# A change to a kernel

A Trainium2 kernel in Tile for eight cores. Each change is traced through the code before it is run; then its result is given, and at the end why.

## The inputs

From the reference program:

~~~python
kernel_name = 'mk_seq_preln_d1_jaxref_r8_f2696e'
_drawn_inputs = setup_float32
def setup_float32(seed: int=0):
    np.random.seed(seed)
    _w = jnp.asarray
    def _L0_attn_setup():
        import jax, jax.numpy as jnp
        import numpy as np
        NUM_HEADS = 16
        HIDDEN = 128
        HEAD = HIDDEN // NUM_HEADS
        key = jax.random.key(0)
        k1, k2 = jax.random.split(key)
        embeddings = jax.random.normal(k1, (4, 256, HIDDEN), dtype=jnp.float32)
        w_qkv = jax.random.normal(k2, (HIDDEN, 3 * HIDDEN), dtype=jnp.float32) * (1.0 / np.sqrt(HIDDEN))
        return {'embeddings': embeddings, 'w_qkv': w_qkv}
    _L0_attn_in = _L0_attn_setup()
    def _L0_ffn_setup():
        import jax, jax.numpy as jnp
        import numpy as np
        EPS = 1e-09
        key = jax.random.key(0)
        k1, k2, k3, k4 = jax.random.split(key, 4)
        B, T, H, D, E = (2, 256, 128, 128, 8)
        x = jax.random.normal(k1, (B, T, H), dtype=jnp.float32)
        gate_w = jax.random.normal(k2, (E, H), dtype=jnp.float32) * 0.02
        gate_up_proj = jax.random.normal(k3, (E, H, 2 * D), dtype=jnp.float32) * 0.02
        down_proj = jax.random.normal(k4, (E, D, H), dtype=jnp.float32) * 0.02
        return {'x': x, 'gate_w': gate_w, 'gate_up_proj': gate_up_proj, 'down_proj': down_proj}
    _L0_ffn_in = _L0_ffn_setup()
    _d = {'L0_attn_embeddings': _L0_attn_in['embeddings'], 'L0_attn_w_qkv': _L0_attn_in['w_qkv'], 'L0_ffn_gate_w': _L0_ffn_in['gate_w'], 'L0_ffn_gate_up_proj': _L0_ffn_in['gate_up_proj'], 'L0_ffn_down_proj': _L0_ffn_in['down_proj']}
    _x0 = _d['L0_attn_embeddings']
    _d['L0_attn_embeddings'] = jax.random.normal(jax.random.fold_in(jax.random.key(0), 1), (16, 512, 128), dtype=_x0.dtype)
    del _x0
    return _d
def setup_float32(seed=0):
    import zlib
    import numpy as np
    out = dict(_drawn_inputs(seed))
    spreads = {}
    factors = {'L0_ffn_gate_w': 8.0, 'L0_ffn_gate_up_proj': 8.0, 'L0_ffn_down_proj': 8.0}
    for name, (base, spread) in spreads.items():
        noise = np.random.default_rng([zlib.crc32(name.encode()), seed]).standard_normal(out[name].shape)
        drawn = base * np.exp(spread * noise) if base else spread * noise
        out[name] = jnp.asarray(drawn.astype(out[name].dtype))
    for name, factor in factors.items():
        out[name] = (out[name] * factor).astype(out[name].dtype)
    return out
def setup_inputs():
    return {k: jnp.asarray(v).astype(jnp.bfloat16) for k, v in setup_float32(0).items()}
~~~

## The kernel

This version passes the check below.

~~~python
import math
import concourse.bass as bass
from concourse import mybir
from concourse.masks import make_identity
F32 = mybir.dt.float32
BF16 = mybir.dt.bfloat16
ACT = mybir.ActivationFunctionType
ALU = mybir.AluOpType
AX = mybir.AxisListType
ENG = mybir.EngineType
NCORE = 8
H = 16
D = 8
HID = 128
NE = 8
SCALE = 1.0 / math.sqrt(128.0)
GROUPS = [list(range(8))]
F2MAX = 40.0
EPS = 1e-9
BLOCKS = [(0, 0, 2), (0, 2, 2), (1, 0, 2), (1, 2, 1), (1, 3, 1)]
def input_shard_spec():
    return {"L0_attn_embeddings": (("core_a", "core_b", "hbm"), None, None)}
def kernel(tc, ins, outs):
    nc = tc.nc
    x_d = ins["L0_attn_embeddings"]
    w_d = ins["L0_attn_w_qkv"]
    gw_d = ins["L0_ffn_gate_w"]
    gu_d = ins["L0_ffn_gate_up_proj"]
    dp_d = ins["L0_ffn_down_proj"]
    out_d = outs[0]
    PSUM = bass.MemoryType.PSUM
    DRAM = bass.MemoryType.DRAM
    with (
        tc.tile_pool(name="const", bufs=1) as cp,
        tc.tile_pool(name="work", bufs=2) as wp,
        tc.tile_pool(name="pt", bufs=5) as pp,
        tc.tile_pool(name="dr", bufs=2, space=DRAM) as drp,
        tc.tile_pool(name="ps_s", bufs=2, space=PSUM) as ps_s,
        tc.tile_pool(name="ps_f", bufs=2, space=PSUM) as ps_f,
        tc.tile_pool(name="ps_o", bufs=1, space=PSUM) as ps_o,
        tc.tile_pool(name="ps_m", bufs=1, space=PSUM) as ps_m,
    ):
        x_sb = cp.tile([128, 2, 4, HID], BF16, name="x_sb")
        xr = x_d.rearrange("b (p t) h -> p b t h", t=4)
        nc.sync.dma_start(out=x_sb[:, 0], in_=xr[:, 0])
        w_sb = cp.tile([128, 384], BF16, name="w_sb")
        nc.scalar.dma_start(out=w_sb[:], in_=w_d[:, :])
        nc.sync.dma_start(out=x_sb[:, 1], in_=xr[:, 1])
        gw_sb = cp.tile([NE, HID], BF16, name="gw_sb")
        nc.sync.dma_start(out=gw_sb[:], in_=gw_d[:, :])
        gu_sb = cp.tile([128, NE, 256], BF16, name="gu_sb")
        nc.sync.dma_start(out=gu_sb[:], in_=gu_d.rearrange("e h q -> h e q"))
        dp_sb = cp.tile([128, NE, HID], BF16, name="dp_sb")
        nc.sync.dma_start(out=dp_sb[:], in_=dp_d.rearrange("e q h -> q e h"))
        warm = cp.tile([128, 512], BF16, name="warm")
        epsb = cp.tile([128, 1], F32, name="epsb")
        epsq = cp.tile([128, 1], F32, name="epsq")
        thr = cp.tile([1, 1], F32, name="thr")
        nhalf = cp.tile([128, 8], F32, name="nhalf")
        vaug = cp.tile([128, 2, 4, H, 9], BF16, name="vaug")
        vsafe = cp.tile([128, 2, 4, H, 9], BF16, name="vsafe")
        idb = cp.tile([128, 128], BF16, name="idb")
        idf = cp.tile([128, 128], F32, name="idf")
        mask = cp.tile([128, H], F32, name="mask")
        bd = cp.tile([128, H, D], F32, name="bd")
        xres = cp.tile([128, 2, 4, HID], F32, name="xres")
        nc.vector.memset(warm[:], 0.0)
        nc.vector.memset(epsb[:], 1e-5)
        nc.vector.memset(thr[:], -F2MAX)
        nc.vector.memset(nhalf[:], -0.5)
        nc.vector.memset(vaug[:, :, :, :, 8:9], 1.0)
        def head_select(t, pat):
            nc.gpsimd.memset(t, 1.0)
            nc.gpsimd.affine_select(
                out=t, in_=t, compare_op=ALU.is_ge, fill=0.0, base=0,
                pattern=[[-8, H]] + pat, channel_multiplier=1,
            )
            nc.gpsimd.affine_select(
                out=t, in_=t, compare_op=ALU.is_ge, fill=0.0, base=7,
                pattern=[[8, H]] + pat, channel_multiplier=-1,
            )
        head_select(mask[:], [])
        head_select(bd[:], [[0, D]])
        make_identity(nc, idb[:])
        nc.gpsimd.tensor_copy(xres[:, 0], x_sb[:, 0])
        nc.gpsimd.tensor_copy(xres[:, 1], x_sb[:, 1])
        kT = [cp.tile([128, 512], BF16, name=f"kT{b}") for b in range(2)]
        qT = [cp.tile([128, 512], BF16, name=f"qT{b}") for b in range(2)]
        qm = [[cp.tile([128, 512], BF16, name=f"qm{b}_{h}") for h in range(H)] for b in range(2)]
        xnT = [cp.tile([128, 512], BF16, name=f"xnT{b}") for b in range(2)]
        gwT = cp.tile([128, NE], F32, name="gwT")
        def warm_pe(n):
            for _ in range(n):
                wps = ps_s.tile([128, 512], F32, name="wps", tag="s")
                nc.tensor.matmul(wps[:], warm[:, 0:128], warm[:], start=True, stop=True)
        def guard_gram():
            gp = ps_f.tile([128, 2, 128], F32, name="gp", tag="f")
            for i in range(2):
                wi = w_sb[:, i * 128 : (i + 1) * 128]
                nc.tensor.matmul(gp[:, i], wi, wi, start=True, stop=True)
            g0 = wp.tile([128, 128], F32, name="g0")
            nc.scalar.copy(g0[:], gp[:, 0])
            return gp, g0
        def guard_norms(gp, g0):
            g1 = wp.tile([128, 128], F32, name="g1")
            nc.vector.tensor_tensor(out=g1[:], in0=g0[:], in1=gp[:, 1], op=ALU.mult)
            g2 = wp.tile([128, 128], F32, name="g2")
            gr = wp.tile([128, 1], F32, name="gr")
            nc.vector.scalar_tensor_tensor(
                out=g2[:], in0=g1[:], scalar=1.0, in1=bd[:].rearrange("p h d -> p (h d)"),
                op0=ALU.mult, op1=ALU.mult, accum_out=gr[:],
            )
            fp = ps_f.tile([1, H], F32, name="fp", tag="f")
            nc.tensor.matmul(fp[:], gr[:], mask[:], start=True, stop=True)
            return fp
        def guard_flag(fp):
            scr = wp.tile([1, H], F32, name="scr")
            flag = wp.tile([1, 1], F32, name="flag")
            nc.scalar.activation(scr[:], fp[:], ACT.Relu, bias=thr[:], accum_out=flag[:])
            return flag
        def safe_attention():
            sp = wp
            xnTs = cp.tile([128, 2, 512], BF16, name="xnTs")
            kTs = cp.tile([128, 2, 512], BF16, name="kTs")
            qTs = cp.tile([128, 2, 512], BF16, name="qTs")
            att = cp.tile([128, 2, 4, HID], F32, name="att")
            nc.gpsimd.memset(vsafe[:], 1.0)
            for b in range(2):
                for t in range(4):
                    xt = x_sb[:, b, t, :]
                    junk = sp.tile([128, HID], F32, name="junk")
                    xc = sp.tile([128, HID], F32, name="xc")
                    nm = sp.tile([128, 1], F32, name="nm")
                    var = sp.tile([128, 1], F32, name="var")
                    xn = sp.tile([128, HID], BF16, name="xns")
                    nc.scalar.activation(junk[:], xt, ACT.Copy, scale=-1.0 / HID, accum_out=nm[:])
                    nc.scalar.activation(xc[:], xt, ACT.Identity, bias=nm[:])
                    nc.scalar.activation(
                        junk[:], xc[:], ACT.Square, scale=1.0 / math.sqrt(HID), accum_out=var[:]
                    )
                    nc.gpsimd.tensor_scalar(var[:], var[:], 1e-5, None, op0=ALU.add)
                    nc.gpsimd.tensor_tensor(out=var[:], in0=var[:], in1=nhalf[:, 0:1], op=ALU.pow)
                    nc.gpsimd.tensor_scalar(xn[:], xc[:], var[:, 0:1], None, op0=ALU.mult)
                    tp = ps_m.tile([128, 128], BF16, name="tps", tag="m")
                    nc.tensor.transpose(tp[:], xn[:], idb[:])
                    nc.scalar.copy(xnTs[:, b, t * 128 : (t + 1) * 128], tp[:])
                for dst, c0 in ((qTs, 0), (kTs, 128)):
                    pr = ps_f.tile([128, 512], F32, name="prs", tag="f")
                    nc.tensor.matmul(
                        pr[:], w_sb[:, c0 : c0 + 128], xnTs[:, b, :], start=True, stop=True
                    )
                    nc.scalar.copy(dst[:, b, :], pr[:])
                vp = ps_f.tile([128, 4, H, D], F32, name="vps", tag="f")
                for t in range(4):
                    nc.tensor.matmul(
                        vp[:, t], xnTs[:, b, t * 128 : (t + 1) * 128], w_sb[:, 256:384],
                        start=True, stop=True,
                    )
                nc.scalar.copy(vsafe[:, b, :, :, 0:8], vp[:])
            with tc.For_i(0, H, 1) as h:
                for b in range(2):
                    qh = sp.tile([128, 512], BF16, name="qhs")
                    mh = sp.tile([128, 1], F32, name="mhs")
                    vh = sp.tile([128, 4, 9], BF16, name="vhs")
                    oh = sp.tile([128, 4, D], F32, name="ohs")
                    nc.gpsimd.tensor_copy(mh[:], mask[:, bass.ds(h, 1)])
                    nc.gpsimd.tensor_copy(vh[:], vsafe[:, b, :, bass.ds(h, 1), :])
                    nc.gpsimd.tensor_scalar(qh[:], qTs[:, b, :], mh[:, 0:1], None, op0=ALU.mult)
                    for t in range(4):
                        s_ps = ps_f.tile([128, 512], F32, name="sps", tag="f")
                        nc.tensor.matmul(
                            s_ps[:], qh[:, t * 128 : (t + 1) * 128], kTs[:, b, :],
                            start=True, stop=True,
                        )
                        sc = sp.tile([128, 512], F32, name="scs")
                        nc.scalar.mul(sc[:], s_ps[:], SCALE)
                        ng = sp.tile([128, 1], F32, name="ngs")
                        nc.vector.tensor_reduce(out=ng[:], in_=sc[:], op=ALU.max, axis=AX.X)
                        nc.vector.tensor_scalar(ng[:], ng[:], -1.0, None, op0=ALU.mult)
                        p = sp.tile([128, 512], BF16, name="pss")
                        nc.scalar.activation(p[:], sc[:], ACT.Exp, bias=ng[:])
                        tp = ps_m.tile([128, 512], BF16, name="tps", tag="m")
                        for kc in range(4):
                            ks = slice(kc * 128, (kc + 1) * 128)
                            nc.tensor.transpose(tp[:, ks], p[:, ks], idb[:])
                        pT = sp.tile([128, 512], BF16, name="pTs")
                        nc.scalar.copy(pT[:], tp[:])
                        op = ps_o.tile([128, 9], F32, name="ops", tag="o")
                        for kc in range(4):
                            nc.tensor.matmul(
                                op[:], pT[:, kc * 128 : (kc + 1) * 128], vh[:, kc, :],
                                start=(kc == 0), stop=(kc == 3),
                            )
                        dr = sp.tile([128, 1], F32, name="drs")
                        nc.vector.reciprocal(dr[:], op[:, 8:9])
                        nc.vector.tensor_scalar(
                            oh[:, t, :], op[:, 0:8], dr[:, 0:1], None, op0=ALU.mult
                        )
                    nc.gpsimd.tensor_copy(
                        att[:, b].rearrange("p t (h d) -> p t h d", d=D)[:, :, bass.ds(h, 1), :],
                        oh[:].unsqueeze(2),
                    )
            nc.gpsimd.tensor_tensor(out=xres[:], in0=xres[:], in1=att[:], op=ALU.add)
            nc.gpsimd.memset(w_sb[:], 0.0)
        def ln_stats(src, nt):
            st = wp.tile([128, nt, 6], F32, name=f"st{nt}")
            mv = wp.tile([128, nt, 2], F32, name=f"mv{nt}")
            for t in range(nt):
                nc.vector.bn_stats(st[:, t, :], src[:, t, :])
            for t in range(nt):
                nc.vector.bn_aggr(mv[:, t, :], st[:, t, :])
            return mv
        def ln_rstd_pool(mv, nt):
            rs = wp.tile([128, nt], F32, name=f"rs{nt}")
            nc.gpsimd.tensor_scalar(rs[:], mv[:, :, 1], 1e-5, None, op0=ALU.add)
            nc.gpsimd.tensor_tensor(out=rs[:], in0=rs[:], in1=nhalf[:, :nt], op=ALU.pow)
            return rs
        def ln_rstd_act(mv, nt):
            rs = wp.tile([128, nt], F32, name=f"rs{nt}")
            nc.scalar.activation(rs[:], mv[:, :, 1], ACT.Sqrt, bias=epsb[:])
            nc.vector.reciprocal(rs[:], rs[:])
            return rs
        def ln_apply(xn, src, mv, rs, t, eng):
            eng.tensor_scalar(
                xn, src, mv[:, t, 0:1], rs[:, t : t + 1], op0=ALU.subtract, op1=ALU.mult
            )
        class StageA:
            def __init__(self, b):
                self.b = b
            def stats(self):
                self.mv = ln_stats(x_sb[:, self.b], 4)
            def rstd(self):
                self.rs = (ln_rstd_act if self.b == 0 else ln_rstd_pool)(self.mv, 4)
            def apply(self):
                self.xn = wp.tile([128, 4, HID], BF16, name="xn")
                for t in (0, 2, 1, 3) if self.b == 0 else range(4):
                    ln_apply(
                        self.xn[:, t, :], x_sb[:, self.b, t, :], self.mv, self.rs, t,
                        nc.gpsimd if self.b == 0 and t >= 2 else nc.vector,
                    )
            def trans(self):
                tp = ps_m.tile([128, 512], BF16, name="tp", tag="m")
                for t in range(4):
                    nc.tensor.transpose(tp[:, t * 128 : (t + 1) * 128], self.xn[:, t, :], idb[:])
                self.tp = tp
            def trans_copy(self):
                nc.vector.tensor_copy(xnT[self.b][:], self.tp[:])
            def qk(self):
                b = self.b
                self.qp = ps_m.tile([128, 512], F32, name="qp", tag="m")
                nc.tensor.matmul(self.qp[:], w_sb[:, 0:128], xnT[b][:], start=True, stop=True)
                self.kp = ps_f.tile([128, 512], F32, name="kp", tag="f")
                nc.tensor.matmul(self.kp[:], w_sb[:, 128:256], xnT[b][:], start=True, stop=True)
            def q_copy(self, sl):
                nc.vector.tensor_copy(qT[self.b][:, sl], self.qp[:, sl])
            def k_copy(self, copy, sl):
                copy(kT[self.b][:, sl], self.kp[:, sl])
            def v(self):
                self.vp = ps_f.tile([128, 4, H, D], F32, name="vp", tag="f")
                for t in range(4):
                    nc.tensor.matmul(
                        self.vp[:, t], xnT[self.b][:, t * 128 : (t + 1) * 128], w_sb[:, 256:384],
                        start=True, stop=True,
                    )
            def v_copy(self):
                nc.vector.tensor_copy(vaug[:, self.b, :, :, 0:8], self.vp[:])
        LO, HI, ALL = slice(0, 256), slice(256, 512), slice(0, 512)
        def make_mask(b, h, eng, sl):
            eng.tensor_scalar(
                qm[b][h][:, sl], qT[b][:, sl], mask[:, h : h + 1], 1.0, op0=ALU.mult, op1=ALU.mult
            )
        def attn_slot(blk, i, o_ps):
            b, t0, nt = BLOCKS[blk]
            q0, nq = t0 * 128, nt * 128
            nh = 2 // nt
            heads = [i * nh + j for j in range(nh)]
            s_ps = ps_s.tile([128, nh, 4, nq], F32, name=f"s_ps{nt}", tag="s")
            for j, h in enumerate(heads):
                for kc in range(4):
                    nc.tensor.matmul(
                        s_ps[:, j, kc], kT[b][:, kc * 128 : (kc + 1) * 128],
                        qm[b][h][:, q0 : q0 + nq], start=True, stop=True,
                    )
            p = pp.tile([128, nh, 4, nq], BF16, name=f"p{nt}", tag="p")
            nc.scalar.activation(p[:], s_ps[:], ACT.Exp, scale=SCALE)
            def pv():
                for j, h in enumerate(heads):
                    for qt in range(nt):
                        for kc in range(4):
                            nc.tensor.matmul(
                                o_ps[:, qt, h, :], p[:, j, kc, qt * 128 : (qt + 1) * 128],
                                vaug[:, b, kc, h, :],
                                start=(h == 0 and qt == 0 and kc == 0), stop=(kc == 3),
                                skip_group_check=True,
                            )
            return pv
        class Post:
            def __init__(self, blk, o_ps, last):
                self.b, self.t0, self.nt = BLOCKS[blk]
                self.o_ps, self.last = o_ps, last
                self.tok = self.nt * 128
                self.ne = 2 // self.nt
                self.gu, self.gs, self.gm, self.tbs = {}, {}, {}, {}
            def norm(self):
                nt, o_ps = self.nt, self.o_ps
                rec = wp.tile([128, nt, H], F32, name=f"rec{nt}")
                nc.vector.reciprocal(rec[:], o_ps[:, :, :, 8])
                ctx = wp.tile([128, nt, H, D], F32, name=f"ctx{nt}")
                nc.vector.tensor_tensor(
                    out=ctx[:], in0=o_ps[:, :, :, 0:8],
                    in1=rec[:].unsqueeze(3).to_broadcast([128, nt, H, D]), op=ALU.mult,
                )
                self.x1 = wp.tile([128, nt, HID], F32, name=f"x1{nt}", bufs=3)
                nc.vector.tensor_tensor(
                    out=self.x1[:], in0=ctx[:].rearrange("p t h d -> p t (h d)"),
                    in1=xres[:, self.b, self.t0 : self.t0 + nt, :], op=ALU.add,
                )
                self.mv = ln_stats(self.x1, nt)
                self.rs = ln_rstd_pool(self.mv, nt)
            def ln2(self):
                nt = self.nt
                self.h2 = h2 = wp.tile([128, nt, HID], F32, name=f"h2{nt}")
                for t in range(nt):
                    ln_apply(h2[:, t, :], self.x1[:, t, :], self.mv, self.rs, t, nc.vector)
            def ln2_t(self, ts):
                nt, h2 = self.nt, self.h2
                if 0 in ts:
                    self.hp = ps_m.tile([128, nt * 128], F32, name=f"hp{nt}", tag="m")
                hp = self.hp
                for t in ts:
                    nc.tensor.transpose(hp[:, t * 128 : (t + 1) * 128], h2[:, t, :], idf[:])
                if nt - 1 in ts:
                    self.h2T32 = wp.tile([128, nt * 128], F32, name=f"h2T32{nt}")
                    nc.vector.tensor_copy(self.h2T32[:], hp[:])
                    self.h2T = wp.tile([128, nt * 128], BF16, name=f"h2T{nt}")
                    nc.vector.tensor_copy(self.h2T[:], self.h2T32[:])
            def logits(self, ts):
                nt = self.nt
                bc = [128, nt, NE]
                if 0 in ts:
                    self.lg = ps_m.tile([128, nt, NE], F32, name=f"lg{nt}", tag="m")
                lg = self.lg
                for t in ts:
                    nc.tensor.matmul(
                        lg[:, t, :], self.h2T32[:, t * 128 : (t + 1) * 128], gwT[:],
                        start=True, stop=True,
                    )
                if nt - 1 not in ts:
                    return
                mx = wp.tile([128, nt], F32, name=f"mx{nt}")
                nc.vector.tensor_reduce(out=mx[:], in_=lg[:], op=ALU.max, axis=AX.X)
                self.sh = wp.tile(bc, F32, name=f"sh{nt}")
                nc.vector.tensor_tensor(
                    out=self.sh[:], in0=lg[:], in1=mx[:].unsqueeze(2).to_broadcast(bc),
                    op=ALU.subtract,
                )
            def rexp(self):
                self.pe = wp.tile([128, self.nt, NE], F32, name=f"pe{self.nt}")
                nc.scalar.activation(self.pe[:], self.sh[:], ACT.Exp)
            def route(self):
                nt, pe = self.nt, self.pe
                bc = [128, nt, NE]
                top = wp.tile([128, nt, 8], F32, name=f"top{nt}")
                for t in range(nt):
                    nc.vector.max(out=top[:, t, :], in_=pe[:, t, :])
                sm = wp.tile([128, nt], F32, name=f"sm{nt}")
                nc.vector.tensor_reduce(out=sm[:], in_=pe[:], op=ALU.add, axis=AX.X)
                e2 = wp.tile([128, nt], F32, name=f"e2{nt}")
                nc.vector.tensor_tensor(
                    out=e2[:], in0=top[:, :, 0], in1=top[:, :, 1], op=ALU.add
                )
                nc.vector.memset(top[:, :, 2:8], -1.0)
                nc.vector.scalar_tensor_tensor(
                    out=sm[:], in0=sm[:], scalar=EPS, in1=e2[:], op0=ALU.mult, op1=ALU.add
                )
                rem = wp.tile(bc, F32, name=f"rem{nt}")
                for t in range(nt):
                    nc.vector.match_replace(
                        out=rem[:, t, :], in_to_replace=top[:, t, :],
                        in_values=pe[:, t, :], imm_value=0.0,
                    )
                nc.vector.scalar_tensor_tensor(
                    out=sm[:], in0=sm[:], scalar=EPS, in1=e2[:], op0=ALU.mult, op1=ALU.add
                )
                sel = wp.tile(bc, F32, name=f"sel{nt}")
                nc.vector.tensor_tensor(out=sel[:], in0=pe[:], in1=rem[:], op=ALU.subtract)
                nc.vector.reciprocal(sm[:], sm[:])
                self.r = wp.tile([128, NE, nt], BF16, name=f"r{nt}")
                nc.vector.scalar_tensor_tensor(
                    out=self.r[:].rearrange("p e t -> p t e"), in0=sel[:], scalar=0.5,
                    in1=sm[:].unsqueeze(2).to_broadcast(bc),
                    op0=ALU.mult, op1=ALU.mult,
                )
                self.c = wp.tile([128, NE, self.tok], BF16, name=f"c{nt}")
            def rbc_dma(self):
                nt = self.nt
                rt = ps_m.tile([NE * nt, 128], BF16, name=f"rt{nt}", tag="m")
                nc.tensor.transpose(rt[:], self.r[:].rearrange("p e t -> p (e t)"), idb[:])
                rts = wp.tile([NE * nt, 128], BF16, name=f"rts{nt}")
                nc.vector.tensor_copy(rts[:], rt[:])
                rd = drp.tile([NE * nt, 128], BF16, name=f"rd{nt}")
                nc.sync.dma_start(out=rd[:], in_=rts[:])
                self.rb = wp.tile([128, NE, self.tok], BF16, name=f"rb{nt}")
                nc.sync.dma_start(
                    out=self.rb[:].rearrange("p e q -> p (e q)"),
                    in_=rd[:].rearrange("a q -> (a q)").unsqueeze(0).to_broadcast([128, NE * self.tok]),
                )
            def rbc_pe(self):
                nt = self.nt
                per = 4 // nt
                self.rb = wp.tile([128, NE, self.tok], BF16, name=f"rb{nt}")
                for i in range(NE // per):
                    es = slice(i * per, (i + 1) * per)
                    rb = ps_f.tile([128, per, self.tok], F32, name=f"rbp{nt}", tag="f")
                    for e in range(per):
                        for t in range(nt):
                            nc.tensor.matmul(
                                rb[:, e, t * 128 : (t + 1) * 128],
                                self.r[:, i * per + e, t : t + 1].to_broadcast([128, 128]), idb[:],
                                start=True, stop=True,
                            )
                    nc.scalar.copy(self.rb[:, es, :], rb[:])
            def gu_mm(self, i, w, gu=None):
                ne, tok = self.ne, self.tok
                if w == 0:
                    if gu is None:
                        gu = ps_f.tile([128, 2, ne, tok], F32, name=f"gu{self.nt}", tag="f")[:]
                    self.gu[i] = gu
                for j in range(ne):
                    nc.tensor.matmul(
                        self.gu[i][:, w, j], gu_sb[:, i * ne + j, w * 128 : (w + 1) * 128],
                        self.h2T[:], start=True, stop=True,
                    )
            def glu_mul(self, i):
                ne, tok, gu = self.ne, self.tok, self.gu[i]
                if i % 2 == 0:
                    self.gs[i // 2] = wp.tile([128, 2, ne, tok], BF16, name="gs", tag="gs", bufs=4)
                    self.gm[i // 2] = wp.tile([128, 2, ne, tok], BF16, name="gm", tag="gm", bufs=4)
                gs, gm = self.gs[i // 2][:, i % 2], self.gm[i // 2][:, i % 2]
                nc.vector.tensor_copy(gs, gu[:, 0])
                nc.vector.tensor_tensor(out=gm, in0=gs, in1=gu[:, 1], op=ALU.mult)
            def glu(self, j):
                ne, tok = self.ne, self.tok
                th = wp.tile([128, 2, ne, tok], BF16, name="th", tag="th", bufs=3)
                nc.scalar.activation(th[:], self.gs[j][:], ACT.Tanh, scale=0.5)
                self.tbs[j] = wp.tile([128, 2, ne, tok], BF16, name="tb", tag="tb", bufs=6)
                nc.vector.scalar_tensor_tensor(
                    out=self.tbs[j][:], in0=th[:], scalar=1.0, in1=self.gm[j][:],
                    op0=ALU.add, op1=ALU.mult,
                )
            def wide(self, j):
                ne, tok = 2 * self.ne, self.tok
                gu = ps_s.tile([128, 2, ne, tok], F32, name=f"guw{self.nt}", tag="s")
                for w in range(2):
                    for e in range(ne):
                        nc.tensor.matmul(
                            gu[:, w, e], gu_sb[:, j * ne + e, w * 128 : (w + 1) * 128],
                            self.h2T[:], start=True, stop=True,
                        )
                th = wp.tile([128, ne, tok], BF16, name="thw", tag="thw", bufs=2)
                nc.scalar.activation(th[:], gu[:, 0], ACT.Tanh, scale=0.5)
                ub = wp.tile([128, ne, tok], BF16, name="ubw", tag="ubw", bufs=2)
                nc.scalar.copy(ub[:], gu[:, 1])
                ta = wp.tile([128, ne, tok], BF16, name="taw", tag="taw", bufs=2)
                nc.vector.scalar_tensor_tensor(
                    out=ta[:], in0=th[:], scalar=1.0, in1=gu[:, 0], op0=ALU.add, op1=ALU.mult
                )
                tb = wp.tile([128, 2, self.ne, tok], BF16, name="tb", tag="tb", bufs=6)
                self.tbs[j] = tb
                nc.vector.tensor_tensor(
                    out=tb[:].rearrange("p a e q -> p (a e) q"), in0=ta[:], in1=ub[:], op=ALU.mult
                )
            def scale(self, i, eng):
                n = 2 * self.ne
                sl = slice(i * n, (i + 1) * n)
                eng.tensor_tensor(
                    out=self.c[:, sl, :], in0=self.tbs[i][:].rearrange("p a e q -> p (a e) q"),
                    in1=self.rb[:, sl, :], op=ALU.mult,
                )
            def down(self):
                for t in range(self.nt):
                    self.down_mm(t, 0, NE)
                self.emit()
            def down_part(self, i0, i1):
                for i in range(i0, min(i1, self.nt * NE)):
                    self.down_mm(i // NE, i % NE, i % NE + 1)
            def down_mm(self, t, e0, e1):
                nt = self.nt
                if t == 0 and e0 == 0:
                    pool, tag = (ps_o, "o") if self.last else (ps_m, "m")
                    self.dn = pool.tile([128, nt, HID], F32, name=f"dn{nt}", tag=tag)
                for e in range(e0, e1):
                    nc.tensor.matmul(
                        self.dn[:, t, :], self.c[:, e, t * 128 : (t + 1) * 128], dp_sb[:, e, :],
                        start=(e == 0), stop=(e == NE - 1),
                    )
            def emit(self):
                nt, dn = self.nt, self.dn
                ob = wp.tile([128, nt * HID], BF16, name=f"ob{nt}")
                nc.vector.tensor_tensor(
                    out=ob[:], in0=self.x1[:].rearrange("p t h -> p (t h)"),
                    in1=dn[:].rearrange("p t h -> p (t h)"), op=ALU.add,
                )
                every = wp.tile([128, NCORE, nt * HID], BF16, name=f"every{nt}")
                with tc.collective(replica_groups=GROUPS, shared_outs=[every[:]], sems=1) as cc:
                    (recv,) = cc.sems
                    inc = cc.remote_dma_broadcast_einops(
                        every[:], ob[:], remote_sem=recv, repeat="R p f -> S p R f"
                    )
                    cc.wait_inc(recv, inc, acquire=[every[:]])
                ov = out_d.rearrange("(r b) (p t) h -> b p r t h", b=2, t=4)
                nc.sync.dma_start(
                    out=ov[self.b, :, :, self.t0 : self.t0 + nt, :],
                    in_=every[:].rearrange("p r (t h) -> p r t h", h=HID),
                )
        a0, a1 = StageA(0), StageA(1)
        with tc.manual_schedule():
            nc.scalar.activation(epsq[:], epsb[:], ACT.Sqrt)
            warm_pe(5)
            gp, g0 = guard_gram()
            warm_pe(3)
            a0.stats()
            fp = guard_norms(gp, g0)
            a0.rstd()
            flag = guard_flag(fp)
            warm_pe(1)
            a0.apply()
            a0.trans()
        unsafe = nc.values_load(
            flag[:].bitcast(mybir.dt.int32), engines=(ENG.PE, ENG.Activation, ENG.DVE, ENG.Pool, ENG.SP)
        )
        with tc.If(unsafe > 0):
            safe_attention()
        slots = [(blk, i) for blk in range(len(BLOCKS)) for i in range(8 * BLOCKS[blk][2])]
        pending = []
        sched = {}
        hold = set()
        late = []
        LATE = max(i for i, blk in enumerate(BLOCKS[:-1]) if blk[2] == 2)
        def at(s, f, pri=1):
            sched.setdefault(s, []).append((pri, f))
        def run_at(s):
            for _, f in sorted(sched.pop(s, []), key=lambda e: e[0]):
                f()
        def gw():
            gwp = ps_m.tile([128, NE], BF16, name="gwp", tag="m")
            nc.tensor.transpose(gwp[:], gw_sb[:], idb[0:NE, 0:NE])
            nc.vector.tensor_copy(gwT[:], gwp[:])
        with tc.manual_schedule():
            warm_pe(2)
            a0.trans_copy()
            a0.qk()
            warm_pe(2)
            a0.k_copy(nc.scalar.copy, LO)
            a0.k_copy(nc.scalar.copy, HI)
            a0.q_copy(LO)
            make_mask(0, 0, nc.vector, LO)
            make_mask(0, 1, nc.vector, LO)
            make_identity(nc, idf[:])
            at(0, lambda: (a0.v(), a0.q_copy(HI), make_mask(0, 2, nc.vector, LO), make_mask(0, 3, nc.vector, LO), a0.v_copy()))
            for h in range(4, H):
                at(h - 3, lambda h=h: make_mask(0, h, nc.vector, LO))
            at(1, a1.stats)
            at(2, a1.rstd)
            at(4, a1.apply)
            at(5, a1.trans)
            at(6, a1.trans_copy)
            at(7, a1.qk)
            at(8, lambda: a1.q_copy(ALL))
            at(9, lambda: a1.k_copy(nc.vector.tensor_copy, ALL))
            at(10, a1.v)
            at(11, a1.v_copy)
            at(12, gw)
            for h in range(H):
                at(3 + h // 2, lambda h=h: make_mask(0, h, nc.gpsimd, HI))
                at(11 + h, lambda h=h: make_mask(1, h, nc.gpsimd, ALL))
            for s, (blk, i) in enumerate(slots):
                nt = BLOCKS[blk][2]
                if i == 0:
                    o_ps = ps_o.tile([128, nt, H, 9], F32, name=f"o_ps{nt}", tag="o")
                pv = attn_slot(blk, i, o_ps)
                pending.append(pv)
                n = 0 if s in hold else 1 if len(pending) < 4 else 2
                while n and len(pending) > 2:
                    pending.pop(0)()
                    n -= 1
                run_at(s)
                if i == 8 * nt - 1 and blk < len(BLOCKS) - 1:
                    P = Post(blk, o_ps, blk >= LATE)
                    hold.update({s + 3, s + 4})
                    at(s + 2, P.norm, 0)
                    if nt == 1:
                        at(s + 5, P.ln2, 0)
                        at(s + 8, lambda P=P: P.ln2_t([0]), 2)
                        at(s + 9, lambda P=P: P.logits([0]), 0)
                        late.append(P)
                        continue
                    at(s + 5, P.ln2, 0)
                    at(s + 7, lambda P=P: P.ln2_t(list(range(P.nt))), 0)
                    for t in range(nt):
                        at(s + 9 + t, lambda P=P, t=t: P.logits([t]), 0)
                    at(s + 10, P.rexp)
                    at(s + 13, P.route, 2)
                    nu = 4 * nt
                    for g in range(nu):
                        k = s + 9 + ((7 * g) // 4 if blk < LATE else g)
                        at(k, lambda P=P, g=g: (P.gu_mm(g, 0), P.gu_mm(g, 1), P.glu_mul(g)))
                        if g % 2:
                            at(k + 2, lambda P=P, g=g: P.glu(g // 2))
                    if blk >= LATE:
                        at(s + 16, P.rbc_dma)
                        late.append(P)
                    else:
                        at(s + 16, P.rbc_dma)
                        for g in range(nu // 2):
                            at(s + 22 + g, lambda P=P, g=g: P.scale(g, nc.gpsimd))
                        for j in range(4):
                            at(s + 28 + j, lambda P=P, j=j: P.down_part(4 * j, 4 * j + 4))
                        at(s + 32, P.emit)
            for k in sorted(sched):
                run_at(k)
            for pv in pending:
                pv()
        P = Post(len(BLOCKS) - 1, o_ps, True)
        P.norm()
        P.ln2()
        P.ln2_t(list(range(P.nt)))
        P.logits(list(range(P.nt)))
        P.rexp()
        for j in range(2 * P.nt):
            P.wide(j)
        P.route()
        P.rbc_pe()
        for Q in late[::-1]:
            if Q.nt == 1:
                Q.rexp()
                for j in range(2):
                    Q.wide(j)
                Q.route()
                Q.rbc_pe()
            for j in range(2 * Q.nt):
                Q.scale(j, nc.vector)
            Q.down()
        for j in range(2 * P.nt):
            P.scale(j, nc.vector)
        P.down()
~~~

## The check

Each version is built for the chip and then run in the instruction-level simulator with its race detector on. The run must end, and the outputs must be finite and agree with the reference within bounds. A version can fail by a data race, a semaphore race, a deadlock, NaN or inf, wrong values, a read of memory that it has not written, or a refusal by the build. The simulator fills memory that was never written with NaN and refuses most reads of bytes that still belong to an earlier tile. Tile gives a tile its slot at its first write; tiles of one tag take their slots in the order in which the code first writes them, while other ready work may be reordered; a deadlock over slots is found when the kernel is built.

## Change 1, to the kernel above

~~~diff
--- before.py
+++ after.py
@@ -300,7 +300,7 @@
                 self.o_ps, self.last = o_ps, last
                 self.tok = self.nt * 128
                 self.ne = 2 // self.nt
-                self.gu, self.gs, self.gm, self.tbs = {}, {}, {}, {}
+                self.gu, self.gs, self.gm, self.tbs, self.th, self.ub = {}, {}, {}, {}, {}, {}
             def norm(self):
                 nt, o_ps = self.nt, self.o_ps
                 rec = wp.tile([128, nt, H], F32, name=f"rec{nt}")
@@ -322,7 +322,7 @@
                 self.h2 = h2 = wp.tile([128, nt, HID], F32, name=f"h2{nt}")
                 for t in range(nt):
                     ln_apply(h2[:, t, :], self.x1[:, t, :], self.mv, self.rs, t, nc.vector)
-            def ln2_t(self, ts):
+            def ln2_t(self, ts, act=False):
                 nt, h2 = self.nt, self.h2
                 if 0 in ts:
                     self.hp = ps_m.tile([128, nt * 128], F32, name=f"hp{nt}", tag="m")
@@ -330,10 +330,13 @@
                 for t in ts:
                     nc.tensor.transpose(hp[:, t * 128 : (t + 1) * 128], h2[:, t, :], idf[:])
                 if nt - 1 in ts:
+                    self.h2T = wp.tile([128, nt * 128], BF16, name=f"h2T{nt}")
+                    if act:
+                        nc.scalar.copy(self.h2T[:], hp[:])
                     self.h2T32 = wp.tile([128, nt * 128], F32, name=f"h2T32{nt}")
                     nc.vector.tensor_copy(self.h2T32[:], hp[:])
-                    self.h2T = wp.tile([128, nt * 128], BF16, name=f"h2T{nt}")
-                    nc.vector.tensor_copy(self.h2T[:], self.h2T32[:])
+                    if not act:
+                        nc.vector.tensor_copy(self.h2T[:], self.h2T32[:])
             def logits(self, ts):
                 nt = self.nt
                 bc = [128, nt, NE]
@@ -405,11 +408,12 @@
                     out=self.rb[:].rearrange("p e q -> p (e q)"),
                     in_=rd[:].rearrange("a q -> (a q)").unsqueeze(0).to_broadcast([128, NE * self.tok]),
                 )
-            def rbc_pe(self):
+            def rbc_pe(self, lo=0, hi=99):
                 nt = self.nt
                 per = 4 // nt
-                self.rb = wp.tile([128, NE, self.tok], BF16, name=f"rb{nt}")
-                for i in range(NE // per):
+                if lo == 0:
+                    self.rb = wp.tile([128, NE, self.tok], BF16, name=f"rb{nt}")
+                for i in range(lo, min(hi, NE // per)):
                     es = slice(i * per, (i + 1) * per)
                     rb = ps_f.tile([128, per, self.tok], F32, name=f"rbp{nt}", tag="f")
                     for e in range(per):
@@ -443,29 +447,37 @@
                 ne, tok = self.ne, self.tok
                 th = wp.tile([128, 2, ne, tok], BF16, name="th", tag="th", bufs=3)
                 nc.scalar.activation(th[:], self.gs[j][:], ACT.Tanh, scale=0.5)
-                self.tbs[j] = wp.tile([128, 2, ne, tok], BF16, name="tb", tag="tb", bufs=6)
+                self.tbs[j] = wp.tile([128, 2, ne, tok], BF16, name="tb", tag="tb", bufs=10)
                 nc.vector.scalar_tensor_tensor(
                     out=self.tbs[j][:], in0=th[:], scalar=1.0, in1=self.gm[j][:],
                     op0=ALU.add, op1=ALU.mult,
                 )
             def wide(self, j):
+                self.wide_mm(j)
+                self.wide_act(j)
+                self.wide_dve(j)
+            def wide_mm(self, j):
                 ne, tok = 2 * self.ne, self.tok
-                gu = ps_s.tile([128, 2, ne, tok], F32, name=f"guw{self.nt}", tag="s")
+                self.gu[j] = gu = ps_s.tile([128, 2, ne, tok], F32, name=f"guw{self.nt}", tag="s")
                 for w in range(2):
                     for e in range(ne):
                         nc.tensor.matmul(
                             gu[:, w, e], gu_sb[:, j * ne + e, w * 128 : (w + 1) * 128],
                             self.h2T[:], start=True, stop=True,
                         )
-                th = wp.tile([128, ne, tok], BF16, name="thw", tag="thw", bufs=2)
+            def wide_act(self, j):
+                ne, tok, gu = 2 * self.ne, self.tok, self.gu[j]
+                self.th[j] = th = wp.tile([128, ne, tok], BF16, name="thw", tag="thw", bufs=4)
                 nc.scalar.activation(th[:], gu[:, 0], ACT.Tanh, scale=0.5)
-                ub = wp.tile([128, ne, tok], BF16, name="ubw", tag="ubw", bufs=2)
+                self.ub[j] = ub = wp.tile([128, ne, tok], BF16, name="ubw", tag="ubw", bufs=4)
                 nc.scalar.copy(ub[:], gu[:, 1])
+            def wide_dve(self, j):
+                ne, tok, gu, th, ub = 2 * self.ne, self.tok, self.gu[j], self.th[j], self.ub[j]
                 ta = wp.tile([128, ne, tok], BF16, name="taw", tag="taw", bufs=2)
                 nc.vector.scalar_tensor_tensor(
                     out=ta[:], in0=th[:], scalar=1.0, in1=gu[:, 0], op0=ALU.add, op1=ALU.mult
                 )
-                tb = wp.tile([128, 2, self.ne, tok], BF16, name="tb", tag="tb", bufs=6)
+                tb = wp.tile([128, 2, self.ne, tok], BF16, name="tb", tag="tb", bufs=10)
                 self.tbs[j] = tb
                 nc.vector.tensor_tensor(
                     out=tb[:].rearrange("p a e q -> p (a e) q"), in0=ta[:], in1=ub[:], op=ALU.mult
@@ -478,22 +490,20 @@
                     in1=self.rb[:, sl, :], op=ALU.mult,
                 )
             def down(self):
-                for t in range(self.nt):
-                    self.down_mm(t, 0, NE)
+                self.down_part(0, NE)
                 self.emit()
-            def down_part(self, i0, i1):
-                for i in range(i0, min(i1, self.nt * NE)):
-                    self.down_mm(i // NE, i % NE, i % NE + 1)
-            def down_mm(self, t, e0, e1):
+            def down_part(self, e0, e1):
                 nt = self.nt
-                if t == 0 and e0 == 0:
+                if e0 == 0:
                     pool, tag = (ps_o, "o") if self.last else (ps_m, "m")
                     self.dn = pool.tile([128, nt, HID], F32, name=f"dn{nt}", tag=tag)
                 for e in range(e0, e1):
-                    nc.tensor.matmul(
-                        self.dn[:, t, :], self.c[:, e, t * 128 : (t + 1) * 128], dp_sb[:, e, :],
-                        start=(e == 0), stop=(e == NE - 1),
-                    )
+                    for t in range(nt):
+                        nc.tensor.matmul(
+                            self.dn[:, t, :], self.c[:, e, t * 128 : (t + 1) * 128],
+                            dp_sb[:, e, :], start=(e == 0 and t == 0), stop=(e == NE - 1),
+                            skip_group_check=True,
+                        )
             def emit(self):
                 nt, dn = self.nt, self.dn
                 ob = wp.tile([128, nt * HID], BF16, name=f"ob{nt}")
@@ -591,8 +601,8 @@
                     at(s + 2, P.norm, 0)
                     if nt == 1:
                         at(s + 5, P.ln2, 0)
-                        at(s + 8, lambda P=P: P.ln2_t([0]), 2)
-                        at(s + 9, lambda P=P: P.logits([0]), 0)
+                        at(s + 7, lambda P=P: P.ln2_t([0]), 2)
+                        at(s + 8, lambda P=P: P.logits([0]), 0)
                         late.append(P)
                         continue
                     at(s + 5, P.ln2, 0)
@@ -608,39 +618,50 @@
                         if g % 2:
                             at(k + 2, lambda P=P, g=g: P.glu(g // 2))
                     if blk >= LATE:
-                        at(s + 16, P.rbc_dma)
                         late.append(P)
                     else:
                         at(s + 16, P.rbc_dma)
                         for g in range(nu // 2):
                             at(s + 22 + g, lambda P=P, g=g: P.scale(g, nc.gpsimd))
                         for j in range(4):
-                            at(s + 28 + j, lambda P=P, j=j: P.down_part(4 * j, 4 * j + 4))
-                        at(s + 32, P.emit)
+                            at(s + 26 + j, lambda P=P, j=j: P.down_part(2 * j, 2 * j + 2))
+                        at(s + 30, P.emit)
+            L, M = late
+            P = Post(len(BLOCKS) - 1, o_ps, True)
+            for pv in pending:
+                pv()
+            P.norm()
             for k in sorted(sched):
                 run_at(k)
-            for pv in pending:
-                pv()
-        P = Post(len(BLOCKS) - 1, o_ps, True)
-        P.norm()
-        P.ln2()
-        P.ln2_t(list(range(P.nt)))
-        P.logits(list(range(P.nt)))
-        P.rexp()
-        for j in range(2 * P.nt):
-            P.wide(j)
-        P.route()
-        P.rbc_pe()
-        for Q in late[::-1]:
-            if Q.nt == 1:
-                Q.rexp()
-                for j in range(2):
-                    Q.wide(j)
-                Q.route()
-                Q.rbc_pe()
-            for j in range(2 * Q.nt):
-                Q.scale(j, nc.vector)
-            Q.down()
-        for j in range(2 * P.nt):
-            P.scale(j, nc.vector)
-        P.down()
+            M.rexp()
+            M.wide_mm(0)
+            M.wide_mm(1)
+            M.wide_act(0)
+            M.route()
+            L.rbc_pe()
+            for j in range(4):
+                L.scale(j, nc.gpsimd)
+            P.ln2()
+            P.ln2_t([0], act=True)
+            M.wide_dve(0)
+            P.logits([0])
+            M.wide_act(1)
+            P.rexp()
+            P.wide_mm(0)
+            P.wide_act(0)
+            M.wide_dve(1)
+            P.wide_mm(1)
+            P.wide_act(1)
+            P.wide_dve(0)
+            P.route()
+            M.rbc_pe()
+            P.wide_dve(1)
+            M.scale(0, nc.vector)
+            M.scale(1, nc.vector)
+            M.down()
+            L.last = False
+            L.down()
+            P.rbc_pe()
+            P.scale(0, nc.vector)
+            P.scale(1, nc.vector)
+            P.down()
~~~

### Trace

1. The hunks in order.
   - `Post.__init__`: adds the dicts `th` and `ub`.
   - `ln2_t`: `act=True` writes `h2T` on ScalarE straight from `hp` (tag m).
   - `rbc_pe`: adds a range `lo, hi`; uses tag f and `rb{nt}`.
   - `glu`/`wide`: `tb` bufs 6 to 10, `thw`/`ubw` bufs 2 to 4; `wide` is split into mm, act and dve parts (tag s).
   - `down`/`down_part`: expert-major order, `start` only at e=0, t=0.
   - Schedule: nt=1 `ln2_t`/`logits` move to s+7/s+8; blk 2 loses `rbc_dma`; `down_part` moves to s+26..29 and `emit` to s+30.
   - Tail: moves inside `tc.manual_schedule()`, with M, L and P interleaved, and `L.last = False`.

2. Which Post is which? Slots are 0-15, 16-31, 32-47, 48-55 and 56-63, so the closing s of blocks 0-3 is 15, 31, 47, 55. `LATE` is 2, the highest nt=2 index in `BLOCKS[:-1]`. `late` gets blk 2 and then blk 3, so `L, M = late` unpacks two: L has nt=2, M has nt=1. The new `P` is blk 4; the earlier lambdas bind `P=P` and keep theirs.

3. Does dropping `start` for t=1 add onto stale data? `dn2` is [128,2,128] fp32, 1024 bytes in one 2 KiB bank. The first matmul (e=0, t=0) has `start=True`. The Trainium skill's PSUM page states that this clears the written bits over the whole bank on the written quadrants, and that a matmul without the flag overwrites where the bit is clear. So e=0, t=1 overwrites columns 128-255, e=1 adds to both halves, and e=7 ends both. No second `start` follows to clear a half-finished group. With nt=1 the flags match the old ones. Closed.

4. Tag m has one slot. Can the earlier `dn` meet another m tile? Block 0: the scales run at 37-40, `down_part` at 41-44 covers experts 0-1, 2-3, 4-5, 6-7, and `emit` is at 45. Block 1's `hp2` is at 38 and its `lg2` is first written at 40 and last read inside `logits([1])` at 41.
   Slot 41 therefore holds both. `logits` is registered with priority 0 and `down_part` with 1, so `run_at` issues the reads of `lg` first and the `dn` write afterwards. Block 1's `rt` comes at 47, after the emit at 45.

5. The next instance. Block 1: scales 53-56, down 57-60, emit 61. L has `hp2` at 54 and `lg2` at 56-57, again with priority 0 ahead of `down_part` at 57. M's `ln2_t` is at 55+7=62 and its `logits` at 63, both after 61. M's `ln2` is at 60, so `h2` exists at 62. No m tile opens between a `dn`'s first write and its read. Closed.

6. Are all operands of the moved downs ready? Block 0's last `glu` is at 24+12+2=38 and `scale(3)` at 40, ahead of 41. Block 1 shifts by 16. All four scales precede the first down in code order.

7. End of the loop. Pending `pv` closures now run before leftover `sched`. The only leftover is `L.glu(3)` at 56+7+2=65; it needs `gs`/`gm` pair 3, finished by `glu_mul(7)` at 63. `P.norm` follows every `pv`, so all `o_ps` columns are written. M's `norm` at 57 and the hold slots are unchanged, so the o handover to blk 4 stands.

8. Tag s has two slots of 4096 bytes. M's tiles 0 and 1 follow the Exp reads of slots 62 and 63. `P.wide_mm(0)` needs M's tile 0 freed: its readers are `M.wide_act(0)` and `M.wide_dve(0)`, both written earlier. `P.wide_mm(1)` needs M's tile 1: `M.wide_act(1)` and `M.wide_dve(1)` also stand earlier. Every wait points backwards in the code, so no cycle forms.

9. Does `wide_dve` read tiles already recycled? `thw` and `ubw` each see four allocations (M0, M1, P0, P1) with four bufs. `taw` is used at once. `tb` sees 16 allocations over 10 bufs: tiles 11-16 reuse 1-6, belonging to blocks 0 and 1, whose scales are done by 56 at the latest. Nothing waits on L's or M's later scale.

10. `L.rbc_pe` with nt=2: `per` is 2, four trips, each tile [128,2,256] fp32 = 2048 bytes, one bank. Trip 0 covers experts 0-1, trip 1 covers 2-3, trip 3 covers 6-7; the `hi` of 99 is capped at 4. A stationary column `r[:, e, t:t+1]` broadcast against `idb` gives r[n] on every partition, the same contents as the DMA broadcast. `lo` is 0, so `rb` is allocated. `L.r` comes from `route` at 60. The copies run on ScalarE, which may read PSUM.

11. `L.scale(j, nc.gpsimd)` reads `tbs` and `rb` and writes `c`, all SBUF, so the ban on GpSimd and PSUM is respected. Slices 0-1 through 6-7 fill `c` before `L.down`.

12. `P.ln2_t([0], act=True)`: ScalarE and VectorE both read `hp` in one bank. Could this be a collision? The PSUM page counts two reads on a bank and quadrant as a collision. Tile serialises same-bank pairs of two engines within a tensor, so the pair is ordered. `h2T` is written before `P.wide_mm(0)` and `h2T32` before `P.logits`. The bf16 value is rounded from the same fp32 data.

13. Tail m and o. m: M's `lg`, P's `hp`, P's `lg`, then L's `dn` because `last` is False; each predecessor's reads stand earlier. o: blk 4's `o_ps` (read by `P.norm`), M's `dn` (read in M's emit), P's `dn`. M's scales 0 and 1 span experts 0-3 and 4-7 after `M.rbc_pe`; P likewise. `x12` has three users and three bufs.

14. Collectives keep the order M, L, P on every core, with the send written before `wait_inc`; emits already ran inside the manual schedule. SBUF grows by 4 KiB for `tb` and 4 KiB for `thw`/`ubw`; the named tiles stay far below 208 KiB. `down_mm` has no caller left.

15. Weighing: no fault was followed to a failure. The riskiest access is the m slot shared at slots 41 and 57, closed by `at(s + 9 + t, lambda P=P, t=t: P.logits([t]), 0)` sorting ahead of `down_part`. The accumulation with one `start` rests on the bank-wide clear. The forecast is that the version passes.

Verdict before the run: it passes the check (chance of passing: 87 in 100).

### Result

The version passed the check.

## Why change 1 passed

A near version deadlocked:

~~~text
concourse.bass_interp.DeadlockException: Deadlock detected!
Tile tb_2348 (needed by I-2349, InstTensorTensor from kernel.py::482) is waiting for a slot of tag 'tb' (without tag= or offset=, a tile's tag is its name) of pool 'work' (bufs=6); all of that tag's slots are held by tb_2029, tb_2132, tb_2198, tb_2236, tb_2302, tb_2331.
If the tiles on a line above must be live at the same time, raise bufs= for their tag or give some of them another tag.
Core 0, ins I-2351, InstMax from kernel.py::368 deadlocked waiting for instruction I-2349, InstTensorTensor from kernel.py::482 to start in instruction I-2351
[cut]
~~~

From that version to this one:

~~~diff
--- before.py
+++ after.py
@@ -448,5 +448,5 @@
                 th = wp.tile([128, 2, ne, tok], BF16, name="th", tag="th", bufs=3)
                 nc.scalar.activation(th[:], self.gs[j][:], ACT.Tanh, scale=0.5)
-                self.tbs[j] = wp.tile([128, 2, ne, tok], BF16, name="tb", tag="tb", bufs=6)
+                self.tbs[j] = wp.tile([128, 2, ne, tok], BF16, name="tb", tag="tb", bufs=10)
                 nc.vector.scalar_tensor_tensor(
                     out=self.tbs[j][:], in0=th[:], scalar=1.0, in1=self.gm[j][:],
@@ -478,5 +478,5 @@
                     out=ta[:], in0=th[:], scalar=1.0, in1=gu[:, 0], op0=ALU.add, op1=ALU.mult
                 )
-                tb = wp.tile([128, 2, self.ne, tok], BF16, name="tb", tag="tb", bufs=6)
+                tb = wp.tile([128, 2, self.ne, tok], BF16, name="tb", tag="tb", bufs=10)
                 self.tbs[j] = tb
                 nc.vector.tensor_tensor(
@@ -639,5 +639,7 @@
             M.wide_act(0)
             M.route()
-            L.rbc_pe(0, 2)
+            L.rbc_pe()
+            for j in range(4):
+                L.scale(j, nc.gpsimd)
             P.ln2()
             P.ln2_t([0], act=True)
@@ -658,10 +660,8 @@
             M.scale(1, nc.vector)
             M.down()
+            L.last = False
+            L.down()
             P.rbc_pe()
             P.scale(0, nc.vector)
             P.scale(1, nc.vector)
             P.down()
-            L.rbc_pe(2, 4)
-            for j in range(4):
-                L.scale(j, nc.gpsimd)
-            L.down()
~~~

The place that decides is tag `tb` of pool `work` in the tail. L makes four `tb` tiles in `glu`, M two and P two in `wide_dve`. A `tb` slot is given back only after that tile's `scale`. Code order puts `P.wide_dve(0)` and `P.wide_dve(1)` ahead of `M.scale(0, nc.vector)`.

In the near version `bufs=6`, and L's scales came after `P.down()`. L's four and M's two then held all six slots when P needed a seventh. The message names six holders, likely those, with `tb_2348` waiting, likely P's first. `InstMax`, likely from `P.route()`, waits for I-2349 to start. M's scales, which would free slots, follow on the same VectorE queue, and L's, on GpSimd, stand in the code after M's and P's `emit`, likely held behind their sends, which need M's scales first, so the wait has no end.

The passing version changes both sides. `bufs=10` exceeds the eight tiles of L, M and P, and the `L.scale(j, nc.gpsimd)` loop now stands before `P.wide_dve(0)`. By count either edit alone would supply the seventh slot; neither was run alone. The deciding rule comes from the message and the code: a tag's tiles wait for a free slot, and the release must not lie behind the waiter. The deadlock was found while building, so that version gives no program for a chip.

The trace in hindsight. The forecast was right. Step 9 decided it: 16 `tb` allocations over 10 slots, so tiles 11-16 reuse tiles 1-6 of blocks 0 and 1, whose scales are issued by slot 56, and "Nothing waits on L's or M's later scale". Step 11 records L's early scales without tying them to slots. One remark overstates: step 14's "far below 208 KiB" rests on no sum, and the printed tiles times their bufs come to roughly 180 KiB a partition, so the room left is modest; the successful build settles that space sufficed. The pass also settles, for the simulator, the shared m slot of steps 4 and 5 and the single `start` of step 3.

To carry over. When a change interleaves several blocks' tails and moves the last reader of a tagged tile, count the tiles live at each new first write against `bufs`, and check that the releasing read is not queued behind the instruction that waits for the slot.
